# A change to a kernel

A Trainium2 kernel in raw Bass. Each change is traced through the code before it is run; then its result is given, and at the end why.

## The kernel

This version passes the check below. Parts that the changes do not touch are left out, as marked.

~~~python
from contextlib import ExitStack
import concourse.bass as bass
from concourse import mybir
ALU = mybir.AluOpType
ACT = mybir.ActivationFunctionType
AX = mybir.AxisListType
F32 = mybir.dt.float32
F32R = mybir.dt.float32r
U32 = mybir.dt.uint32
P = 128
LN_EPS = 1e-5
FP32_EPS = 1.1920929e-07
def over(ap, axis, shape):
    return ap.unsqueeze(axis).broadcast_to(shape)
def ffn_phase(nc, tag, persist, T, D, E, F, finish):
# ... lines 16 to 26 stand in the diff
    with ExitStack() as ctx:
        def sb(name, shape, dt=F32):
            return ctx.enter_context(nc.sbuf_tensor(tag + name, shape, dt))
        def sem(name):
            return nc.alloc_semaphore(tag + name)
        xn = sb("xn", [P, GT, D])
        xTh, xTl = sb("xTh", [P, 4 * P], F32R), sb("xTl", [P, 4 * P], F32R)
# ... lines 34 to 36 left out
        beats, ties = sb("beats", [P, GT * E, E]), sb("ties", [P, GT * E, E])
# ... lines 38 to 41 left out
        ends = sb("ends", [P, 5, E])
        posf = sb("posf", [P, 2 * GT])
        sidx = sb("sidx", [P, 2 * GT], U32)
        gidx = sb("gidx", [P, 2 * GT], U32)
        pos_all = sb("pos_all", [P, GROUPS * 2 * GT])
        comb_all = sb("comb_all", [P, GROUPS * 2 * GT])
        past = sb("past", [1, NT, E])
# ... lines 49 to 55 stand in the diff
        ysb = sb("ysb", [P, 2, 2, D])
        yg = sb("yg", [P, 2, GT, D])
        xw = sb("xw", [P, 2, D])
        settled = sb("settled", [P, 2])
        bst, mv = sb("bst", [P, GT, 6]), sb("mv", [P, GT, 2])
# ... lines 61 to 72 stand in the diff
        logits_ready, logits_done = sem("logits_ready"), sem("logits_done")
        shifted, exp_done = sem("shifted"), sem("exp_done")
        mask_done, ranks_ready = sem("mask_done"), sem("ranks_ready")
        chain = sem("chain")
        slots_done, experts_done = sem("slots_done"), sem("experts_done")
        scattered = sem("scattered")
        io_go = sem("io_go")
# ... lines 80 to 86 left out
        LINKS = 27
        def cut(start, size):
            return slice(start, start + size) if isinstance(start, int) else bass.ds(start, size)
        def pe_three(out, ah, al, bh, bl, first=True, last=True):
            nc.tensor.matmul(out, ah, bh, start=first, stop=False)
            nc.tensor.matmul(out, al, bh, start=False, stop=False)
            return nc.tensor.matmul(out, ah, bl, start=False, stop=last)
# ... lines 94 to 103 stand in the diff
            n = g * NT + j
            pe.wait_ge(xsl_done, n + 1)
            if not (head and j < 2):
                pe.wait_ge(relu_done, n - 1)
            ah, al, w = xsh[:, j % 2, :], xsl[:, j % 2, :], bass.ds(e * F, F)
            pe_three(psG[:, j % 2, :], ah, al, WgH[:, w], WgL[:, w]).then_inc(gate_ready, 1)
            if not (head and j < 1):
                pe.wait_ge(hid_done, n)
            pe_three(psU[:, 0, :], ah, al, WuH[:, w], WuL[:, w]).then_inc(up_ready, 1)
        def pe_hidT(pe, g, j, head):
            n = g * NT + j
            pe.wait_ge(hid_done, n + 1)
            if not (head and j < 2):
                pe.wait_ge(hl_done, n - 1)
            for f in range(FS):
                i = nc.tensor.transpose(psH[:, j % 2, f * P:f * P + P], h[:, j % 2, f * P:f * P + P], ident[:, :])
            i.then_inc(hidT, 1)
        def pe_down(pe, g, j, e, head):
# ... lines 122 to 132 stand in the diff
            nc.scalar.activation(xsh[:, j % 2, :], psT[:, 0, 0:P], ACT.Copy).then_inc(xsh_done, 1)
        def act_relu(act, g, j, head):
            n = g * NT + j
            act.wait_ge(gate_ready, n + 1)
            if not (head and j < 2):
                act.wait_ge(hid_done, n - 1)
            nc.scalar.activation(rg[:, j % 2, :], psG[:, j % 2, :], ACT.Relu).then_inc(relu_done, 1)
        def act_hh(act, g, j, head):
            n = g * NT + j
            act.wait_ge(hidT, n + 1)
            if not (head and j < 2):
                act.wait_ge(down_ready, n - 1)
            nc.scalar.activation(hh[:, j % 2, :], psH[:, j % 2, :], ACT.Copy).then_inc(hh_done, 1)
        def act_y(act, g, j, head):
            pair = j // 2
            act.wait_ge(down_ready, g * NT + j + 1)
# ... lines 149 to 154 stand in the diff
                                    ALU.subtract).then_inc(xsl_done, 1)
        def dve_hid(dve, g, j, head):
            n = g * NT + j
            dve.wait_ge(relu_done, n + 1)
            dve.wait_ge(up_ready, n + 1)
            if not (head and j < 2):
                dve.wait_ge(hidT, n - 1)
            nc.vector.tensor_tensor(h[:, j % 2, :], rg[:, j % 2, :], psU[:, 0, :], ALU.mult).then_inc(hid_done, 1)
        def dve_hl(dve, g, j):
            dve.wait_ge(hh_done, g * NT + j + 1)
            nc.vector.tensor_tensor(hl[:, j % 2, :], psH[:, j % 2, :], hh[:, j % 2, :].bitcast(F32),
                                    ALU.subtract).then_inc(hl_done, 1)
        def sp_load(sp, g, pair, head):
            q = g * PAIRS + pair
            here = (g & 1) * PAIRS + pair
# ... lines 170 to 187 stand in the diff
        def dve_norm(dve, g, start):
            if not start:
                dve.wait_ge(scattered, g * 16 * IN_FLIGHT)
            for t in range(GT):
                k = cut(g * GT + t, 1)
                i = nc.vector.tensor_scalar(xn[:, t:t + 1, :], X[:, k, :], stats[:, k, 0:1], rstd[:, k],
                                            ALU.subtract, ALU.mult)
            i.then_inc(norm_done, 1)
        def pe_normT(pe, g, c, start):
# ... lines 197 to 203 left out
            for t in range(4):
                i = nc.tensor.transpose(psR[:, 0, t * P:t * P + P], xn[:, 4 * c + t, :], ident[:, :])
            i.then_inc(normT, 1)
        def act_xTh(act, g, c):
            act.wait_ge(normT, QC * g + c + 1)
            nc.scalar.activation(xTh[:, :], psR[:, 0, :], ACT.Copy).then_inc(xTh_done, 1)
        def dve_xTl(dve, g, c):
            dve.wait_ge(xTh_done, QC * g + c + 1)
            nc.vector.tensor_tensor(xTl[:, :], psR[:, 0, :], xTh[:, :].bitcast(F32), ALU.subtract).then_inc(xTl_done, 1)
        def pe_logits(pe, g, c):
            pe.wait_ge(xTl_done, QC * g + c + 1)
            for t in range(4):
                k = slice(t * P, t * P + P)
                i = pe_three(psR[:, 0, t * E:t * E + E], xTh[:, k], xTl[:, k], WrH[:, :], WrL[:, :])
# ... lines 218 to 225 left out
        def along(row):
            return over(red[:, row, :], 2, (P, GT, E))
        def flat(t):
            return t[:, :, :].rearrange("p t e -> p (t e)")
        def dve_route(dve, g, step):
            count = [(0, 1, 4, 9, 16, 19, 24, 25, LINKS)[step]]
            upto = (0, 1, 4, 9, 16, 19, 24, 25, LINKS)[step + 1]
            def link(ins):
                count[0] += 1
                ins.then_inc(chain, 1)
                dve.wait_ge(chain, g * LINKS + count[0])
            if step == 0:
                dve.wait_ge(logits_done, QC * g + QC)
                link(nc.vector.tensor_reduce(red[:, 0, :], lg[:, :, :], AX.X, ALU.max))
                nc.vector.tensor_tensor(lg[:, :, :], lg[:, :, :], along(0), ALU.subtract).then_inc(shifted, 1)
            elif step == 1:
                dve.wait_ge(exp_done, g + 1)
                link(nc.vector.tensor_reduce(red[:, 1, :], ex[:, :, :], AX.X, ALU.add))
                link(nc.vector.reciprocal(red[:, 2, :], red[:, 1, :]))
                link(nc.vector.tensor_tensor(lg[:, :, :], ex[:, :, :], along(2), ALU.mult))
            elif step == 2:
                mine = over(flat(lg), 2, (P, GT * E, E))
                for t in range(GT):
                    other, k = lg[:, t:t + 1, :].broadcast_to((P, E, E)), slice(t * E, t * E + E)
# ... lines 250 to 256 stand in the diff
                count[0] += 1
                dve.wait_ge(mask_done, g + 1)
                dve.sem_inc(chain, 1)
            elif step == 3:
                for r, (pick, place) in enumerate(((pick1, 0.0), (pick2, 1.0))):
                    link(nc.vector.scalar_tensor_tensor(out=flat(pick), in0=flat(rank), scalar=place, in1=flat(lg),
                                                        op0=ALU.is_equal, op1=ALU.mult))
                    link(nc.vector.tensor_reduce(red[:, 3 + r, :], pick[:, :, :], AX.X, ALU.add))
                link(nc.vector.tensor_tensor(red[:, 5, :], red[:, 3, :], red[:, 4, :], ALU.add))
                link(nc.vector.tensor_scalar(red[:, 6, :], red[:, 5, :], FP32_EPS, None, ALU.add))
# ... lines 267 to 270 left out
            elif step == 4:
                dve.wait_ge(ranks_ready, g + 1)
                link(nc.vector.tensor_scalar(ends[:, 0, :], psR[:, 0, 256:256 + E], P / 2 - 0.5, 1.0 / P,
                                             ALU.add, ALU.mult))
                link(nc.vector.tensor_scalar(ends[:, 1, :], ends[:, 0, :], MAGIC, -MAGIC, ALU.add, ALU.add))
                link(nc.vector.tensor_tensor_scan(out=ends[:, 2, :], data0=persist["one8"][:, :], data1=ends[:, 1, :],
                                                  initial=0.0, op0=ALU.mult, op1=ALU.add))
            elif step == 5:
                link(nc.vector.tensor_tensor(ends[:, 3, :], ends[:, 2, :], ends[:, 1, :], ALU.subtract))
                link(nc.vector.tensor_scalar(ends[:, 4, :], ends[:, 3, :], float(P), gbase[:, 0:1], ALU.mult, ALU.add))
                link(nc.vector.tensor_tensor(slot[:, :, :], psR[:, 0, 0:GT * E].rearrange("p (t e) -> p t e", e=E),
                                             over(ends[:, 4, :], 1, (P, GT, E)), ALU.add))
# ... lines 283 to 286 left out
                for r, pick in enumerate((pick1, pick2)):
                    i = nc.vector.tensor_reduce(posf[:, r * GT:r * GT + GT], pick[:, :, :], AX.X, ALU.add)
                link(i)
            elif step == 6:
                nc.vector.tensor_copy(sidx[:, :], posf[:, :]).then_inc(slots_done, 1)
                nc.vector.tensor_scalar(pos_all[:, cut(g * 2 * GT, 2 * GT)], posf[:, :], 1.0, None, ALU.mult)
                link(nc.vector.tensor_scalar(gbase[:, :], gbase[:, :], -1.0, float(NT * P), ALU.mult, ALU.add))
            else:
                link(nc.vector.tensor_tensor(past[:, :, :], jt[:, :, :], over(ends[0:1, 2, :], 1, (1, NT, E)), ALU.is_ge))
                link(nc.vector.tensor_reduce(pastn[:, :], past[:, :, :], AX.X, ALU.add))
# ... lines 297 to 309 left out
        def pool_scatter(pool, g, start):
            pool.wait_ge(slots_done, g + 1)
            if not start:
                pool.wait_ge(scattered, g * 16 * IN_FLIGHT)
                pool.wait_ge(xsT, (g - 1) * NT + 1)
            pool.sem_inc(scatter_go, 1)
            for r in (0, 1):
                for t in range(GT):
                    k = r * GT + t
                    pool.indirect_dma_start(xsort, bass.IndirectOffsetOnAxis(ap=sidx[:, k:k + 1], axis=0),
# ... lines 320 to 323 left out
        def pool_gather(pool, g):
            pool.wait_ge(gidx_done, g + 1)
            for b in (0, 1):
                pool.wait_ge(y_stored[b], 16 * (PAIRS // 2) * (g + 1))
            pool.sem_inc(gather_go, 1)
            for t in range(GT):
                for r in (0, 1):
                    k = r * GT + t
                    pool.indirect_dma_start(yg[:, r, t, :], None, ysort,
                                            bass.IndirectOffsetOnAxis(ap=gidx[:, k:k + 1], axis=0))\
                        .then_inc(gathered[t // 4], 16)
        def dve_combine(dve, g, t):
# ... lines 336 to 340 left out
            nc.vector.scalar_tensor_tensor(out=xw[:, t % 2, :], in0=yg[:, 0, t, :], scalar=comb_all[:, cut(c, 1)],
                                           in1=X[:, k, :].rearrange("p t d -> p (t d)"),
                                           op0=ALU.mult, op1=ALU.add).then_inc(half_added, 1)
# ... lines 344 to 346 left out
            nc.vector.scalar_tensor_tensor(out=X[:, k, :].rearrange("p t d -> p (t d)"), in0=yg[:, 1, t, :],
                                           scalar=comb_all[:, cut(c + GT, 1)], in1=xw[:, t % 2, :],
                                           op0=ALU.mult, op1=ALU.add).then_inc(x_done, 1)
# ... lines 350 to 354 left out
            dve.wait_ge(bst_done, 2 * g + 2)
            nc.vector.tensor_copy(settled[:, :], bst[:, 0, 0:2])
            for t in range(GT):
                i = nc.vector.bn_aggr(mv[:, t, :], bst[:, t, :])
            i.then_inc(mv_done, 1)
            dve.wait_ge(mv_done, g + 1)
            nc.vector.tensor_scalar(stats[:, cut(g * GT, GT), :], mv[:, :, :], 1.0, None, ALU.mult)
# ... lines 362 to 367 stand in the diff
                        pe_xsT(pe, g, j + 1)
                    else:
# ... lines 370 to 385 stand in the diff
                        (pe_normT(pe, g + 1, c // 2, False) if c % 2 == 0 else pe_logits(pe, g + 1, c // 2))
                    if j == AT_RANKS:
                        pe_ranks(pe, g + 1)
        def act_group(act, g, first, last, held):
            for j in range(NT):
                if j < NT - 1:
                    act_xsh(act, g, j + 1)
                elif not last:
# ... lines 394 to 397 left out
                elif not first:
# ... lines 399 to 401 left out
                elif not first:
                    act_y(act, g - 1, NT - 2 + j, False)
                if not last:
# ... lines 405 to 409 left out
        def dve_group(dve, g, first, last, held):
            for j in range(NT):
                if j < NT - 1:
                    dve_xsl(dve, g, j + 1)
                elif not last:
                    dve_xsl(dve, g + 1, 0)
                dve_hid(dve, g, j, first)
                if j >= 1:
# ... lines 418 to 423 stand in the diff
                        dve_norm(dve, g + 1, False)
                    if 0 <= c < 2 * QC:
                        (dve_xTl(dve, g + 1, c // 2) if c % 2 == 0 else dve_logits(dve, g + 1, c // 2))
                    if AT_SOFTMAX <= j < AT_SOFTMAX + 4:
                        dve_route(dve, g + 1, j - AT_SOFTMAX)
                    if AT_RANKS <= j < AT_RANKS + 4:
# ... lines 430 to 435 left out
                    if j == NT - 1 and not finish:
                        dve_stats(dve, g - 1)
        def pool_group(pool, g, first, last, held):
            if not first:
                pool_gather(pool, g - 1)
            if not last:
# ... lines 442 to 455 stand in the diff
            sp.wait_ge(x_done, GT * (g + 1))
            sp.dma_start(persist["out"][:, cut(g * GT, GT), :], X[:, cut(g * GT, GT), :]).then_inc(out_done, 16)
        def over_groups(eng, body):
            held = {}
            body(eng, 0, True, False, held)
            with eng.Fori(1, GROUPS - 1) as g:
                body(eng, g, False, False, held)
            body(eng, GROUPS - 1, False, True, held)
        end = GROUPS - 1
# ... lines 465 to 471 stand in the diff
                sp.wait_ge(y_stored[b], 16 * (PAIRS // 2) * GROUPS)
            if finish:
                sp_out(sp, end)
                sp.wait_ge(out_done, 16 * GROUPS)
        @block.tensor
        def _(pe):
# ... lines 478 to 483 left out
            pe_hidT(pe, end, NT - 1, False)
            for j in (NT - 2, NT - 1):
                pe_down(pe, end, j, pe_expert(pe, end, j), False)
        @block.scalar
        def _(act):
# ... lines 489 to 493 left out
            act_hh(act, end, NT - 1, False)
            for j in (NT - 2, NT - 1):
                act_y(act, end, j, False)
        @block.vector
        def _(dve):
            nc.vector.memset(gbase[:, :], 0.0)
            nc.vector.tensor_scalar(mask[:, 0:GT * E], persist["ident"][:, 0:GT * E], 0.0, None, ALU.mult)
            dve_norm(dve, 0, True)
            for c in range(QC):
                dve_xTl(dve, 0, c)
                dve_logits(dve, 0, c)
            for step in range(8):
                dve_route(dve, 0, step)
# ... lines 507 to 512 stand in the diff
            if not finish:
                dve_stats(dve, end)
        @block.gpsimd
        def _(pool):
            pool.wait_ge(persist["cleared"][0], 16 * persist["FILLS"])
            pool.wait_ge(persist["cleared"][1], 3 * 16 * persist["FILLS"])
            pool_scatter(pool, 0, True)
            over_groups(pool, pool_group)
            pool_gather(pool, end)
def moe_constants(nc, tag, persist, ins, T, D, E, F, first):
    X, stats = persist["X"], persist["stats"]
    W = E * F
    TILES = T // P
    with ExitStack() as ctx:
        raw = [ctx.enter_context(nc.sbuf_tensor(tag + f"raw{k}", [P, W], F32)) for k in range(3)]
        wr = ctx.enter_context(nc.sbuf_tensor(tag + "wr", [P, E], F32))
        bst = ctx.enter_context(nc.sbuf_tensor(tag + "bst0", [P, TILES, 6], F32))
        in_w = [ctx.enter_context(nc.semaphore(tag + f"in_w{k}")) for k in range(3)]
        in_x = [ctx.enter_context(nc.semaphore(tag + f"in_x{k}")) for k in range(4)]
        in_wr = ctx.enter_context(nc.semaphore(tag + "in_wr"))
        high = ctx.enter_context(nc.semaphore(tag + "high"))
        bst_ready = ctx.enter_context(nc.semaphore(tag + "bst_ready"))
        made = ctx.enter_context(nc.semaphore(tag + "made"))
        tri = ctx.enter_context(nc.sbuf_tensor(tag + "tri", [P, P], F32))
# ... lines 537 to 543 stand in the diff
        def _(sp):
            sp.dma_start(wr[:, :], ins["WrT"]).then_inc(in_wr, 16)
            for k in range(4 if first else 0):
                sp.dma_start(X[:, k * Q:k * Q + Q, :], persist["x"][:, k * Q:k * Q + Q, :]).then_inc(in_x[k], 16)
            for k in range(3):
                sp.dma_start(raw[k][:, :], ins[pairs[k][2]]).then_inc(in_w[k], 16)
        @block.gpsimd
        def _(pool):
            ident, later, jti = persist["ident"], persist["later"], persist["jti"]
            nc.gpsimd.iota(jti[:, :, :], pattern=[[1, NT], [0, E]], base=0, channel_multiplier=0).then_inc(made, 1)
            nc.gpsimd.memset(ident[:, :], 0.0)
            nc.gpsimd.memset(tri[:, :], 1.0)
            nc.gpsimd.memset(persist["one8"][:, :], 1.0)
            nc.gpsimd.memset(later[:, :, :], 1.0).then_inc(made, 1)
            pool.wait_ge(made, 2)
            nc.gpsimd.affine_select(out=ident[:, :], in_=ident[:, :], compare_op=ALU.not_equal, fill=1.0,
# ... lines 560 to 569 stand in the diff
                part = rows[half * NT * P:(half + 1) * NT * P, :].rearrange("(p r) d -> p (r d)", p=P)
                for k in range(persist["FILLS"]):
                    act.dma_start(part[:, k * ZC:k * ZC + ZC], persist["zero"][:, :]).then_inc(signal, 16)
            if first:
                act.wait_ge(zeroed, 1)
                clear(persist["xsort"], 0, persist["cleared"][0])
            act.wait_ge(in_wr, 16)
# ... lines 577 to 583 stand in the diff
                clear(persist["ysort"], 1, persist["cleared"][1])
            act.wait_ge(made, 3)
            nc.scalar.activation(persist["before"][:, :], tri[:, :], ACT.Copy)
        @block.vector
        def _(dve):
            if first:
                nc.vector.memset(persist["zero"][:, :].bitcast(U32), 0).then_inc(zeroed, 1)
# ... lines 591 to 593 left out
            dve.wait_ge(made, 1)
            nc.vector.tensor_copy(persist["jt"][:, :, :], persist["jti"][:, :, :])
            dve.wait_ge(high, 1)
            nc.vector.tensor_tensor(persist["WrL"][:, :], wr[:, :], persist["WrH"][:, :].bitcast(F32), ALU.subtract)
            for k in range(4 if first else 0):
                dve.wait_ge(in_x[k], 16)
                for t in range(k * Q, k * Q + Q):
                    i = nc.vector.bn_stats(bst[:, t, :], X[:, t, :])
                i.then_inc(bst_ready, 1)
                dve.wait_ge(bst_ready, k + 1)
                for t in range(k * Q, k * Q + Q):
# ... lines 605 to 612 stand in the diff
    with ExitStack() as ctx:
        v = ctx.enter_context(nc.sbuf_tensor(tag + "v", [P, TILES], F32))
        r = ctx.enter_context(nc.sbuf_tensor(tag + "r", [P, TILES], F32))
        q = ctx.enter_context(nc.sbuf_tensor(tag + "q", [P, TILES], F32))
        link = ctx.enter_context(nc.semaphore(tag + "link"))
        block = ctx.enter_context(nc.Block(tag + "norm"))
        LINKS = 6
# ... lines 620 to 625 left out
        def _(dve):
            def root(n, out):
# ... lines 628 to 635 left out
                nc.vector.scalar_tensor_tensor(out=out, in0=v[:, :], scalar=1.5, in1=q[:, :],
                                               op0=ALU.add, op1=ALU.mult).then_inc(link, 1)
                dve.wait_ge(link, n * LINKS + 6)
            nc.vector.tensor_scalar(v[:, :], stats[:, :, 1], LN_EPS, None, ALU.add).then_inc(link, 1)
            root(0, rstd[:, :])
            if inner:
# ... lines 642 to 646 left out
                nc.vector.tensor_scalar(v[:, :], r[:, :], FP32_EPS, None, ALU.add).then_inc(link, 1)
                root(1, persist["rmsin"][:, :])
def attention_constants(nc, persist, ins):
    A = persist["attn"]
    D = ins["mixA"].shape[0]
    with ExitStack() as ctx:
        raw = ctx.enter_context(nc.sbuf_tensor("aw_raw", [P, 4 * P], F32))
# ... lines 654 to 659 left out
        high = ctx.enter_context(nc.semaphore("aw_high"))
# ... lines 661 to 665 left out
        def _(sp):
            sp.dma_start(raw[:, :], ins["wproj"]).then_inc(raw_in, 16)
            sp.dma_start(woT[:, :], ins["woT"]).then_inc(loaded, 16)
            sp.dma_start(A["mixA"][:, :], ins["mixA"]).then_inc(loaded, 16)
            sp.dma_start(A["lam"][:, :], ins["lambdas"]).then_inc(lam_in, 16)
            for n in ("mixB", "wv", "w1", "w2", "b2", "w_in", "w_out", "slam", "lm", "lmT", "compress", "publish", "expand"):
                sp.dma_start(A[n][:, :], ins[n]).then_inc(loaded, 16)
            sp.wait_ge(loaded, 16 * 15)
        @block.scalar
        def _(act):
            act.wait_ge(raw_in, 16)
            nc.scalar.activation(A["wpH"][:, :], raw[:, :], ACT.Copy).then_inc(high, 1)
# ... lines 678 to 684 left out
        def _(dve):
# ... lines 686 to 698 left out
            dve.wait_ge(high, 1)
            nc.vector.tensor_tensor(A["wpL"][:, :], raw[:, :], A["wpH"][:, :].bitcast(F32), ALU.subtract)
            dve.wait_ge(lam_in, 16)
            nc.vector.tensor_scalar(A["oml"][:, :], A["lam"][:, :], -1.0, 1.0, ALU.mult, ALU.add)
# ... lines 703 to 711 left out
def attention_phase(nc, persist, T, BATCH):
    A = persist["attn"]
    X, stats, rstd, ident = persist["X"], persist["stats"], persist["rstd"], persist["ident"]
    rmsin = persist["rmsin"]
    D, DH = 128, A["DH"]
# ... lines 717 to 723 left out
    with ExitStack() as ctx:
        def sb(name, shape, dt=F32):
            return ctx.enter_context(nc.sbuf_tensor("at_" + name, shape, dt))
        def sem(name):
            return ctx.enter_context(nc.semaphore("at_" + name))
# ... lines 729 to 794 left out
        def half(h):
            return slice(h * H, h * H + H)
        def tile_cols(t):
            return slice(t * P, t * P + P)
        def xtiles(b):
            return slice(b * TT, b * TT + TT) if isinstance(b, int) else bass.ds(b * TT, TT)
        def xtile(b, t):
            return slice(b * TT + t, b * TT + t + 1) if isinstance(b, int) else bass.ds(b * TT + t, 1)
        def pe_xT(pe, b, q, h, start):
# ... lines 804 to 806 left out
            for t in range(4):
                i = nc.tensor.transpose(psS[:, h, tile_cols(t)], xn[:, 4 * h + t, :], ident[:, :])
# ... lines 809 to 848 left out
        def act_base(act, b, q, h):
            act.wait_ge(base_ready, 2 * b + h + 1)
            nc.scalar.activation(base[:, q, 4 * h:4 * h + 4, :].rearrange("p t d -> p (t d)"), psM[:, :],
                                 ACT.Copy).then_inc(base_done, 1)
# ... lines 853 to 866 left out
        def pe_row(pe, b, g):
# ... lines 868 to 873 left out
            for t in range(4):
                i = nc.tensor.transpose(psM[0:R + 1, tile_cols(t)], A["mpad"][:, TT * m + 4 * h + t, :], ident[:, :])
            i.then_inc(row_ready, 1)
        def act_xT(act, b, q, h, start):
# ... lines 878 to 881 left out
            nc.scalar.activation(xnT[:, half(h)], psS[:, h, :], ACT.Copy, accum_out=rsum[:, h:h + 1]).then_inc(xT_done, 1)
            if h == 0 and not start:
                act.wait_ge(proj_ready, 8 * b)
            nc.scalar.activation(xnTh[:, half(h)], psS[:, h, :], ACT.Copy).then_inc(xTh_done, 1)
        def act_proj(act, b, k, start):
# ... lines 887 to 889 left out
            nc.scalar.activation(projh[0:R, k % 2, :], psS[0:R, k % 2, :], ACT.Copy).then_inc(projh_done, 1)
# ... lines 891 to 899 left out
        def act_row(act, b, q, g):
            m, h = group(g)
            act.wait_ge(row_ready, 4 * b + g + 1)
            nc.scalar.activation(A["Q"][R:R + 1, q, m, half(h)], psM[R:R + 1, :], ACT.Copy).then_inc(row_done, 1)
        def dve_y(dve, b, q, start):
            if not start:
                dve.wait_ge(r1_ready, b)
            for t in range(TT):
                k = xtile(b, t)
                i = nc.vector.tensor_scalar(Y[:, t:t + 1, :], X[:, k, :], stats[:, k, 0:1], rstd[:, k],
                                            ALU.subtract, ALU.mult)
            i.then_inc(y_done, 1)
            dve.wait_ge(y_done, b + 1)
            nc.vector.tensor_tensor(X[:, xtiles(b), :], X[:, xtiles(b), :], Y[:, :, :], ALU.add).then_inc(xr_done, 1)
# ... lines 914 to 918 left out
        def pool_xTl(pool, b, q, h):
            pool.wait_ge(xTh_done, 2 * b + h + 1)
            nc.gpsimd.tensor_tensor(xnTl[:, half(h)], xnT[:, half(h)], xnTh[:, half(h)].bitcast(F32),
                                    ALU.subtract).then_inc(xTl_done, 1)
        def dve_proj(dve, b, q, k):
# ... lines 924 to 926 left out
            nc.vector.scalar_tensor_tensor(out=A[side][0:R, q, m, half(h)], in0=projh[0:R, k % 2, :].bitcast(F32),
                                           scalar=A["sgn" + side][0:R, :], in1=psS[0:R, h, :],
                                           op0=ALU.mult, op1=ALU.add).then_inc(proj_done, 1)
# ... lines 930 to 933 left out
        def dve_ema(dve, b, start):
# ... lines 935 to 939 left out
            nc.vector.tensor_tensor_scan(out=ssmT[:, :], data0=A["lam"][:, 0:1].broadcast_to((P, SEQ)),
                                         data1=ema_in[:, :], initial=0.0, op0=ALU.mult, op1=ALU.add).then_inc(ema_done, 1)
        def dve_r1(dve, b, q):
            n = [RCH * b]
            def link(ins):
                n[0] = n[0] + 1
                ins.then_inc(rchain, 1)
                dve.wait_ge(rchain, n[0])
# ... lines 948 to 955 left out
            link(nc.vector.tensor_scalar(col[0:64, 1:2], col[0:64, 0:1], 1.0, None, ALU.add))
# ... lines 957 to 963 left out
        def dve_r2(dve, b, q):
            n = [RCH * b + 5]
            def link(ins):
                n[0] = n[0] + 1
                ins.then_inc(rchain, 1)
                dve.wait_ge(rchain, n[0])
            dve.wait_ge(r2_ready, b + 1)
            nc.vector.tensor_copy(acol[:, :], psS[0:NL, 1, 8:9])
            link(nc.vector.tensor_tensor(p3[:, 0:3], psS[:, 1, 0:3], A["b2"][:, :], ALU.add))
            link(nc.vector.tensor_reduce(p3[:, 4:5], p3[:, 0:3], AX.X, ALU.max))
            nc.vector.tensor_scalar(p3[:, 0:3], p3[:, 0:3], p3[:, 4:5], None, ALU.subtract).then_inc(r2_shift, 1)
# ... lines 975 to 977 left out
            link(nc.vector.tensor_tensor(pl[:, q, 0:1], p3[:, 1:2], p3[:, 2:3], ALU.add))
            nc.vector.scalar_tensor_tensor(out=pl[:, q, 1:2], in0=pl[:, q, 0:1], scalar=-1.0, in1=A["slam"][:, :],
                                           op0=ALU.mult, op1=ALU.mult).then_inc(r2_done, 1)
        def dve_r3(dve, b, q):
            dve.wait_ge(r3_ready, b + 1)
            dve.wait_ge(ema_done, b + 1)
            nc.vector.scalar_tensor_tensor(out=ssmT[:, SEQ - 1:SEQ], in0=psS[:, 1, 16:17], scalar=p3[:, 2:3],
                                           in1=ssmT[:, SEQ - 1:SEQ], op0=ALU.mult, op1=ALU.add).then_inc(r3_done, 1)
# ... lines 986 to 1029 left out
        def dve_mix(dve, b, q, t):
# ... lines 1031 to 1039 left out
            nc.vector.scalar_tensor_tensor(out=O[:, t, :], in0=psM[:, 0:D], scalar=coef[:, t, 0:1],
                                           in1=base[:, q, t, :], op0=ALU.mult, op1=ALU.add).then_inc(mchain, 1)
            dve.wait_ge(mchain, n + 3)
            nc.vector.scalar_tensor_tensor(out=O[:, t, :], in0=psM[:, D + 1:2 * D + 1], scalar=coef[:, t, 1:2],
                                           in1=O[:, t, :], op0=ALU.mult, op1=ALU.add).then_inc(o_done, 1)
        def dve_ms(dve, b):
            dve.wait_ge(sq_done, TT * b + TT)
            nc.vector.tensor_scalar(ms[:, :], ss[:, :], 1.0 / D, FP32_EPS, ALU.mult, ALU.add).then_inc(ms_done, 1)
# ... lines 1048 to 1056 left out
        def pe_bus(pe, b, k):
# ... lines 1058 to 1061 left out
            else:
# ... lines 1063 to 1065 left out
                elif k == 2:
# ... lines 1067 to 1070 left out
        def dve_bus(dve, b, k):
            dve.wait_ge(bus_ready, 4 * b + k + 1)
            if k == 0:
                i = nc.vector.tensor_scalar(busc[:, 0:1], psM[:, 0:1], ybus[:, :], 1.0 / SEQ, ALU.add, ALU.mult)
            elif k == 1:
# ... lines 1076 to 1079 left out
        def dve_x(dve, b):
# ... lines 1081 to 1083 left out
            nc.vector.tensor_tensor(O[:, :, :], X[:, k, :], O[:, :, :], ALU.add).then_inc(xa_done, 1)
            dve.wait_ge(xa_done, 2 * b + 1)
            dve.wait_ge(bus_ready, 4 * b + 4)
            nc.vector.tensor_tensor(O[:, :, :], O[:, :, :], psM[:, 0:D].unsqueeze(1).broadcast_to((P, TT, D)),
                                    ALU.add).then_inc(xa_done, 1)
# ... lines 1089 to 1099 left out
        def pe_turn(pe, b, q, first, last):
            for u in range(UNITS):
# ... lines 1102 to 1109 left out
                if not last:
# ... lines 1111 to 1127 left out
            if not last:
                for g in range(4):
                    pe_row(pe, b + 1, g)
        def act_turn(act, b, q, first, last):
            for u in range(UNITS):
# ... lines 1133 to 1135 left out
                if not last:
# ... lines 1137 to 1147 left out
            if not last:
                for g in range(4):
                    act_row(act, b + 1, 1 - q, g)
        def dve_turn(dve, b, q, first, last):
            for u in range(UNITS):
# ... lines 1153 to 1156 left out
                if not last:
# ... lines 1158 to 1179 left out
                if not last and u >= 8:
# ... lines 1181 to 1183 left out
        def pool_turn(pool, b, q, first, last):
            if not last:
# ... lines 1186 to 1197 left out
        end, eq = BATCH - 1, (BATCH - 1) % 2
        block = ctx.enter_context(nc.Block("at_block"))
        @block.tensor
        def _(pe):
# ... lines 1202 to 1215 left out
            for t in range(TT):
                pe_mix(pe, end, eq, t)
            for k in range(4):
                pe_bus(pe, end, k)
        @block.scalar
        def _(act):
# ... lines 1222 to 1232 left out
            for t in range(TT):
                act_sq(act, end, t)
        @block.vector
        def _(dve):
# ... lines 1237 to 1248 left out
            for t in range(TT):
                dve_mix(dve, end, eq, t)
            dve_ms(dve, end)
            dve_o2(dve, end)
            for k in range(3):
                dve_bus(dve, end, k)
            dve_x(dve, end)
        @block.gpsimd
        def _(pool):
# ... lines 1258 to 1260 left out
            pool_rr(pool, end)
def program(nc, ins, out):
    T, D = ins["x"].shape
    E = ins["WrT"].shape[1]
    F = ins["WgT"].shape[1] // E
    BATCH = ins["batches"]
# ... lines 1267 to 1269 left out
    with ExitStack() as ctx:
        def sb(name, shape, dt=F32, where=None):
            return (where or ctx).enter_context(nc.sbuf_tensor(name, shape, dt))
        persist = {
# ... lines 1274 to 1277 left out
            "ident": sb("ident", [P, P]),
# ... lines 1279 to 1281 left out
        GROUPS = 4
        GT = TILES // GROUPS
        NT = 2 * GT + E - 1
        NT += NT % 2
        NT += 2 * (NT // 2 % 2)
        slots = 2 * NT * P
        persist["GROUPS"], persist["GT"], persist["NT"], persist["ZC"] = GROUPS, GT, NT, 640
        persist["xsort"] = nc.dram_tensor("xsort", (slots, D), F32, kind="Internal").ap()
        persist["ysort"] = nc.dram_tensor("ysort", (slots, D), F32, kind="Internal").ap()
        persist["zero"] = sb("zero", [P, persist["ZC"]])
        persist["cleared"] = [ctx.enter_context(nc.semaphore(f"cleared{k}")) for k in (0, 1)]
# ... lines 1293 to 1303 stand in the diff
                moe_constants(nc, tag, persist, ins, T, D, E, F, first)
                norm_phase(nc, tag, persist, T, False)
                with nc.cleanup_on_exit():
                    ffn_phase(nc, tag, persist, T, D, E, F, not first)
        moe("ffn1_", True)
        with ExitStack() as here:
            A = {"DH": DH}
            for n in ("mixA", "mixB", "wv", "w1", "w2", "b2", "w_in", "w_out", "slam", "lm", "lmT", "compress",
                      "publish", "expand", "lambdas"):
                A["lam" if n == "lambdas" else n] = sb("a_" + n, list(ins[n].shape), F32, here)
            A["wpH"], A["wpL"] = (sb("a_" + n, [P, 4 * P], F32R, here) for n in ("wpH", "wpL"))
            A["mpad"] = sb("a_mpad", [P, 2 * SEQ // P, 3 * DH + 1], F32, here)
            A["V1"] = sb("a_V1", [P, 2, SEQ // P, DH + 1], F32, here)
            A["half"] = sb("a_half", [P, SEQ // P], F32, here)
            A["ones"] = sb("a_ones", [P, P], F32, here)
            A["Wc"] = sb("a_Wc", [P, 2 * (D + 1)], F32, here)
            A["sgnQ"], A["sgnK"], A["oml"] = (sb("a_" + n, [P, 1], F32, here) for n in ("sgnQ", "sgnK", "oml"))
            A["Q"], A["K"] = (sb("a_" + n, [P, 2, 2, SEQ], F32R, here) for n in ("Q", "K"))
# ... lines 1322 to 1326 left out
def kernel(**inputs):
# ... lines 1328 to 1333 left out
    E, F, D = g["L0_ffn_Wg"].shape
    B, S, _ = g["L0_attn_x"].shape
    def rows(a):
        return np.broadcast_to(a, (128, a.size))
    arrays = {
        "x": g["L0_attn_x"].reshape(B * S, D),
        "WrT": g["L0_ffn_Wr"].T,
        "WgT": g["L0_ffn_Wg"].transpose(2, 0, 1).reshape(D, E * F),
        "WuT": g["L0_ffn_Wu"].transpose(2, 0, 1).reshape(D, E * F),
        "WdT": g["L0_ffn_Wd"].reshape(E, D, F // 128, 128).transpose(3, 0, 2, 1).reshape(128, E * F // 128 * D),
# ... lines 1344 to 1350 left out
        "b2": rows(g["L0_attn_router_b2"]),
        "w_in": rows(g["L0_attn_w_norm_in"]),
        "w_out": rows(g["L0_attn_w_norm_out"]),
        "slam": rows(g["L0_attn_slr_lam"].reshape(1)),
# ... lines 1355 to 1362 left out
    ins = {k: nc.dram_tensor("in_" + k, v.shape, mb.dt.from_np(v.dtype), kind="ExternalInput").ap() for k, v in arrays.items()}
# ... lines 1364 to 1368 left out
~~~

## The check

Each version is built for the chip and then run in the instruction-level simulator with its race detector on. The run must end, and the outputs must be finite and agree with the reference within bounds. A version can fail by a data race, a semaphore race, a deadlock, NaN or inf, wrong values, a read of memory that it has not written, or a refusal by the build. The simulator fills memory that was never written with NaN and refuses most reads of bytes that still belong to an earlier tile.

## Change 1, to the kernel above

~~~diff
--- before.py
+++ after.py
@@ -16,11 +16,12 @@
     X, rstd, stats = persist["X"], persist["rstd"], persist["stats"]
     ident = persist["ident"]
     WrH, WrL, later = persist["WrH"], persist["WrL"], persist["later"]
-    WgH, WgL, WuH, WuL, WdH, WdL = (persist[n] for n in ("WgH", "WgL", "WuH", "WuL", "WdH", "WdL"))
+    WgH, WgL, WuH, WuL, Wd = (persist[n] for n in ("WgH", "WgL", "WuH", "WuL", "Wd"))
     before, ones_r, jt = persist["before"], persist["ones_r"], persist["jt"]
     xsort, ysort = persist["xsort"], persist["ysort"]
     GROUPS, GT, NT = persist["GROUPS"], persist["GT"], persist["NT"]
     FS = F // P
+    AHEAD = 4
     PAIRS = NT // 2
     IN_FLIGHT = 2 * GT
     MAGIC = 1.5 * 2.0 ** 23
@@ -49,7 +50,7 @@
         pastn = sb("pastn", [1, NT])
         expert = sb("expert", [1, GROUPS * NT], U32)
         gbase = sb("gbase", [P, 1])
-        xs = sb("xs", [P, 2, 2, D])
+        xs = sb("xs", [P, AHEAD, 2, D])
         xsh, xsl = sb("xsh", [P, 2, P], F32R), sb("xsl", [P, 2, P], F32R)
         rg, h = sb("rg", [P, 2, F]), sb("h", [P, 2, F])
         hh, hl = sb("hh", [P, 2, F], F32R), sb("hl", [P, 2, F], F32R)
@@ -61,12 +62,12 @@
         def bank(name, n=1):
             return ctx.enter_context(nc.psum_tensor(tag + name, [P, n, 512], F32))
         psG, psU, psH, psT, psY, psR = bank("psG", 2), bank("psU"), bank("psH", 2), bank("psT"), bank("psY"), bank("psR")
-        xs_in = [sem("xs_in0"), sem("xs_in1")]
+        xs_in = [sem(f"xs_in{k}") for k in range(AHEAD)]
         xsT, xsh_done, xsl_done = sem("xsT"), sem("xsh_done"), sem("xsl_done")
         gate_ready, up_ready = sem("gate_ready"), sem("up_ready")
         relu_done, hid_done = sem("relu_done"), sem("hid_done")
         hidT, hh_done, hl_done = sem("hidT"), sem("hh_done"), sem("hl_done")
-        down_ready, y_copied = sem("down_ready"), sem("y_copied")
+        down_ready, y_copied, y_summed = sem("down_ready"), sem("y_copied"), sem("y_summed")
         y_stored = [sem("y_stored0"), sem("y_stored1")]
         norm_done = sem("norm_done")
         normT, xTh_done, xTl_done = sem("normT"), sem("xTh_done"), sem("xTl_done")
@@ -94,10 +95,10 @@
         def pe_xsT(pe, g, j):
             n, pair = g * NT + j, j // 2
             if j % 2 == 0:
-                pe.wait_ge(xs_in[pair % 2], 16 * (g * (PAIRS // 2) + pair // 2 + 1))
+                pe.wait_ge(xs_in[pair % AHEAD], 16 * (g * (PAIRS // AHEAD) + pair // AHEAD + 1))
             if not (isinstance(n, int) and n == 0):
                 pe.wait_ge(xsl_done, n)
-            nc.tensor.transpose(psT[:, 0, 0:P], xs[:, pair % 2, j % 2, :], ident[:, :]).then_inc(xsT, 1)
+            nc.tensor.transpose(psT[:, 0, 0:P], xs[:, pair % AHEAD, j % 2, :], ident[:, :]).then_inc(xsT, 1)
         def pe_expert(pe, g, j):
             return pe.value_load(expert[0:1, cut(g * NT + j, 1)], min_val=0, max_val=E - 1)
         def pe_up(pe, g, j, e, head):
@@ -122,11 +123,15 @@
             n = g * NT + j
             pe.wait_ge(hl_done, n + 1)
             if not (head and j < 1):
-                pe.wait_ge(y_copied, n)
+                pe.wait_ge(y_summed, n)
             for f in range(FS):
-                k, w = slice(f * P, f * P + P), bass.ds(e * F + f * P, P)
-                i = pe_three(psY[:, 0, 0:D], hh[:, j % 2, k], hl[:, j % 2, k], WdH[:, w], WdL[:, w],
-                             f == 0, f == FS - 1)
+                k, w = slice(f * P, f * P + P), e * (2 * F) + f * 2 * D
+                if f == FS - 1:
+                    nc.tensor.matmul(psY[:, 0, 0:D], hl[:, j % 2, k], Wd[:, bass.ds(w, D)], start=False, stop=False)
+                i = nc.tensor.matmul(psY[:, 0, 0:2 * D], hh[:, j % 2, k], Wd[:, bass.ds(w, 2 * D)],
+                                     start=f == 0, stop=f == FS - 1)
+                if f < FS - 1:
+                    nc.tensor.matmul(psY[:, 0, 0:D], hl[:, j % 2, k], Wd[:, bass.ds(w, D)], start=False, stop=False)
             i.then_inc(down_ready, 1)
         def act_xsh(act, g, j):
             act.wait_ge(xsT, g * NT + j + 1)
@@ -149,6 +154,11 @@
             if j % 2 == 0 and not (head and j < 4):
                 act.wait_ge(y_stored[pair % 2], 16 * (g * (PAIRS // 2) + pair // 2))
             nc.scalar.activation(ysb[:, pair % 2, j % 2, :], psY[:, 0, 0:D], ACT.Copy).then_inc(y_copied, 1)
+        def dve_ysum(dve, g, j):
+            pair = j // 2
+            dve.wait_ge(y_copied, g * NT + j + 1)
+            nc.vector.tensor_tensor(ysb[:, pair % 2, j % 2, :], psY[:, 0, D:2 * D], ysb[:, pair % 2, j % 2, :],
+                                    ALU.add).then_inc(y_summed, 1)
         def dve_xsl(dve, g, j):
             dve.wait_ge(xsh_done, g * NT + j + 1)
             nc.vector.tensor_tensor(xsl[:, j % 2, :], psT[:, 0, 0:P], xsh[:, j % 2, :].bitcast(F32),
@@ -170,18 +180,17 @@
             rows = xsort.rearrange("(t p) d -> p t d", p=P)[:, cut(2 * here, 2), :]
             if pair == 0:
                 sp.wait_ge(scattered, (g + 1) * 16 * IN_FLIGHT)
-            if not (head and pair < 2):
-                sp.wait_ge(xsT, 2 * q - 2)
+            if not (head and pair < AHEAD):
+                sp.wait_ge(xsT, 2 * q - 2 * AHEAD + 2)
             sp.sem_inc(io_go, 1)
-            sp.dma_start(xs[:, pair % 2, :, :], rows)\
-                .then_inc(xs_in[pair % 2], 16)
+            sp.dma_start(xs[:, pair % AHEAD, :, :], rows).then_inc(xs_in[pair % AHEAD], 16)
         def sp_store(sp, g, pair):
             q = g * PAIRS + pair
             here = (g & 1) * PAIRS + pair
             rows = ysort.rearrange("(t p) d -> p t d", p=P)[:, cut(2 * here, 2), :]
             if pair == 0 and not (isinstance(g, int) and g < 2):
                 sp.wait_ge(gidx_done, g)
-            sp.wait_ge(y_copied, 2 * q + 2)
+            sp.wait_ge(y_summed, 2 * q + 2)
             sp.sem_inc(io_go, 1)
             sp.dma_start(rows, ysb[:, pair % 2, :, :])\
                 .then_inc(y_stored[pair % 2], 16)
@@ -250,7 +259,8 @@
                     nc.vector.tensor_tensor(beats[:, k, :], other, mine[:, k, :], ALU.is_gt)
                     i = nc.vector.tensor_tensor(ties[:, k, :], other, mine[:, k, :], ALU.is_equal)
                 link(i)
-                link(nc.vector.tensor_tensor(ties[:, :, :], ties[:, :, :], later[:, :, :], ALU.mult))
+                by_tile = ties[:, :, :].rearrange("p (t e) j -> p t e j", e=E)
+                link(nc.vector.tensor_tensor(by_tile, by_tile, over(later[:, :, :], 1, (P, GT, E, E)), ALU.mult))
                 link(nc.vector.tensor_tensor(beats[:, :, :], beats[:, :, :], ties[:, :, :], ALU.add))
                 link(nc.vector.tensor_reduce(flat(rank), beats[:, :, :], AX.X, ALU.add))
                 nc.vector.tensor_scalar(mask[:, GT * E:], flat(rank), 1.5, None, ALU.is_lt).then_inc(mask_done, 1)
@@ -362,6 +372,9 @@
         AT_CHUNK, AT_SOFTMAX, AT_RANKS = 2, 2 + 2 * QC, 2 + 2 * QC + 6
         AT_COMBINE = NT - GT - 2
         def pe_group(pe, g, first, last, held):
+            e = {}
+            if not first:
+                e[-2], e[-1] = (pe_expert(pe, g - 1, j) for j in (NT - 2, NT - 1))
             for j in range(NT):
                 if not (last and j == NT - 1):
                     if j < NT - 1:
@@ -370,16 +383,18 @@
                         pe_xsT(pe, g + 1, 0)
                 if j == 0:
                     pe.wait_ge(experts_done, g + 1)
-                e = pe_expert(pe, g, j)
-                pe_up(pe, g, j, e, first)
+                    e[0] = pe_expert(pe, g, 0)
+                pe_up(pe, g, j, e[j], first)
+                if j < NT - 1:
+                    e[j + 1] = pe_expert(pe, g, j + 1)
                 if j >= 1:
                     pe_hidT(pe, g, j - 1, first)
                 elif not first:
-                    pe_hidT(pe, g - 1, NT - 1 + 0, False)
+                    pe_hidT(pe, g - 1, NT - 1, False)
                 if j >= 2:
-                    pe_down(pe, g, j - 2, pe_expert(pe, g, j - 2), first)
+                    pe_down(pe, g, j - 2, e[j - 2], first)
                 elif not first:
-                    pe_down(pe, g - 1, NT - 2 + j, pe_expert(pe, g - 1, NT - 2 + j), False)
+                    pe_down(pe, g - 1, NT - 2 + j, e[j - 2], False)
                 if not last:
                     c = j - AT_CHUNK
                     if 0 <= c < 2 * QC:
@@ -418,6 +433,10 @@
                     dve_hl(dve, g, j - 1)
                 elif not first:
                     dve_hl(dve, g - 1, NT - 1)
+                if j >= 2:
+                    dve_ysum(dve, g, j - 2)
+                elif not first:
+                    dve_ysum(dve, g - 1, NT - 2 + j)
                 if not last:
                     c = j - AT_CHUNK
                     if j == 0:
@@ -442,14 +461,15 @@
                 pool_scatter(pool, g + 1, False)
         def sp_group(sp, g, first, last, held):
             for pair in range(PAIRS):
-                if pair < PAIRS - 1:
-                    sp_load(sp, g, pair + 1, first)
-                elif not last:
-                    sp_load(sp, g + 1, 0, False)
+                if pair < PAIRS - AHEAD + 1:
+                    sp_load(sp, g, pair + AHEAD - 1, first)
                 if pair >= 1:
                     sp_store(sp, g, pair - 1)
                 elif not first:
                     sp_store(sp, g - 1, PAIRS - 1)
+            if not last:
+                for pair in range(AHEAD - 1):
+                    sp_load(sp, g + 1, pair, False)
             if finish and not first:
                 sp_out(sp, g - 1)
         def sp_out(sp, g):
@@ -465,7 +485,8 @@
         block = ctx.enter_context(nc.Block(tag + "block"))
         @block.sync
         def _(sp):
-            sp_load(sp, 0, 0, True)
+            for pair in range(AHEAD - 1):
+                sp_load(sp, 0, pair, True)
             over_groups(sp, sp_group)
             sp_store(sp, end, PAIRS - 1)
             for b in (0, 1):
@@ -507,6 +528,8 @@
             dve_xsl(dve, 0, 0)
             over_groups(dve, dve_group)
             dve_hl(dve, end, NT - 1)
+            for j in (NT - 2, NT - 1):
+                dve_ysum(dve, end, j)
             dve_gidx(dve, end)
             for t in range(GT):
                 dve_combine(dve, end, t)
@@ -537,7 +560,11 @@
         ones0 = ctx.enter_context(nc.sbuf_tensor(tag + "ones0", [P, P], F32))
         GT, NT, ZC = persist["GT"], persist["NT"], persist["ZC"]
         zeroed = ctx.enter_context(nc.semaphore(tag + "zeroed"))
-        pairs = [("WgH", "WgL", "WgT"), ("WuH", "WuL", "WuT"), ("WdH", "WdL", "WdT")]
+        both = persist["Wd"][:, :].rearrange("p (k c d) -> p k c d", c=2, d=D)
+        pairs = [(persist["WgH"][:, :], persist["WgL"][:, :], "WgT"), (persist["WuH"][:, :], persist["WuL"][:, :], "WuT"),
+                 (both[:, :, 0, :], both[:, :, 1, :], "WdT")]
+        def whole(k):
+            return raw[k][:, :].rearrange("p (k d) -> p k d", d=D) if k == 2 else raw[k][:, :]
         Q = TILES // 4
         block = ctx.enter_context(nc.Block(tag + "setup"))
         @block.sync
@@ -560,10 +587,10 @@
                                     base=0, pattern=[[-1, P]], channel_multiplier=1)
             nc.gpsimd.affine_select(out=tri[:, :], in_=tri[:, :], compare_op=ALU.is_gt, fill=0.0,
                                     base=0, pattern=[[1, P]], channel_multiplier=-1)
-            nc.gpsimd.affine_select(out=later[:, :, :].rearrange("p (t e) j -> p t e j", e=E),
-                                    in_=later[:, :, :].rearrange("p (t e) j -> p t e j", e=E),
+            nc.gpsimd.affine_select(out=later[:, :, :],
+                                    in_=later[:, :, :],
                                     compare_op=ALU.is_gt, fill=0.0, base=0,
-                                    pattern=[[0, GT], [1, E], [-1, E]], channel_multiplier=0).then_inc(made, 1)
+                                    pattern=[[1, E], [-1, E]], channel_multiplier=0).then_inc(made, 1)
         @block.scalar
         def _(act):
             def clear(rows, half, signal):
@@ -577,7 +604,7 @@
             nc.scalar.activation(persist["WrH"][:, :], wr[:, :], ACT.Copy).then_inc(high, 1)
             for k in range(3):
                 act.wait_ge(in_w[k], 16)
-                nc.scalar.activation(persist[pairs[k][0]][:, :], raw[k][:, :], ACT.Copy).then_inc(high, 1)
+                nc.scalar.activation(pairs[k][0], whole(k), ACT.Copy).then_inc(high, 1)
             if first:
                 clear(persist["xsort"], 1, persist["cleared"][1])
                 clear(persist["ysort"], 0, persist["cleared"][1])
@@ -605,8 +632,7 @@
                     nc.vector.bn_aggr(stats[:, t, :], bst[:, t, :])
             for k in range(3):
                 dve.wait_ge(high, k + 2)
-                nc.vector.tensor_tensor(persist[pairs[k][1]][:, :], raw[k][:, :],
-                                        persist[pairs[k][0]][:, :].bitcast(F32), ALU.subtract)
+                nc.vector.tensor_tensor(pairs[k][1], whole(k), pairs[k][0].bitcast(F32), ALU.subtract)
 def norm_phase(nc, tag, persist, T, inner):
     stats, rstd = persist["stats"], persist["rstd"]
     TILES = T // P
@@ -1293,11 +1319,12 @@
         persist["FILLS"] = NT * D // persist["ZC"]
         def moe(tag, first):
             with ExitStack() as here:
-                for n in ("WgH", "WgL", "WuH", "WuL", "WdH", "WdL"):
+                for n in ("WgH", "WgL", "WuH", "WuL"):
                     persist[n] = sb(tag + n, [P, E * F], F32R, here)
+                persist["Wd"] = sb(tag + "Wd", [P, 2 * E * F], F32R, here)
                 persist["WrH"], persist["WrL"] = (sb(tag + n, [P, E], F32R, here) for n in ("WrH", "WrL"))
                 persist["before"], persist["ones_r"] = (sb(tag + n, [P, P], F32R, here) for n in ("before", "ones_r"))
-                persist["later"] = sb(tag + "later", [P, GT * E, E], F32, here)
+                persist["later"] = sb(tag + "later", [P, E, E], F32, here)
                 persist["one8"] = sb(tag + "one8", [P, E], F32, here)
                 persist["jt"] = sb(tag + "jt", [1, NT, E], F32, here)
                 persist["jti"] = sb(tag + "jti", [1, NT, E], mybir.dt.int32, here)
~~~

### Trace

**Step 1. The diff, in order.**
- Weights: WdH and WdL become one `Wd`; `AHEAD = 4`.
- `xs` goes from 2 to 4 pair slots.
- `xs_in` becomes four semaphores; `y_summed` is new.
- `pe_xsT`: slot and wait count go by AHEAD.
- `pe_down`: one 2·D-wide matmul with hh and one D-wide matmul with hl per f, into psY; it waits on y_summed.
- `dve_ysum`: adds psY columns D:2D to ysb.
- `sp_load`, `sp_store`: new slot, wait and signal.
- `later` shrinks to [P, E, E] and is broadcast over tiles.
- `pe_group`: expert registers are kept in a dict.
- `dve_group`: ysum for tile j-2.
- `sp_group`: loads run three pairs ahead; loads of group g+1 move after the pair loop. The prologue loads three pairs; the DVE tail gains two ysums.
- Setup: `both`, `whole`, and the `later` select pattern.
- `moe`: allocations of Wd and later.

**Step 2. Sizes.** `dve_route` uses `ident[:, 0:GT * E]` with a 128-wide ident, so GT·E is at most 128. Tiles are handled four at a time over QC chunks. `ZC` is 640 with `FILLS = NT * D // ZC`; D = 128 makes FILLS whole when NT is a multiple of 5. With E = 8 (the name `one8`) and GT = 16, NT is 32 + 7 = 39, then 40; PAIRS = 20 and FILLS = 8. That is consistent with AT_COMBINE = 40 - 16 - 2 = 22 following AT_RANKS = 16. For any GT that is a multiple of 4 with E = 8, 2·GT + 7 rounds up to a multiple of 8, so PAIRS is a multiple of 4. Numbers below use NT = 40, PAIRS = 20.

**Step 3. Space.** xs grows from 2048 to 4096 bytes per partition. later falls from 128·8·4 = 4096 to 256. Wd has the bytes of WdH plus WdL. The net is a decrease.

**Step 4. xs slots.** Does a load overwrite a slot that the transpose still reads? Pair q lands on the slot of pair q-4, whose tiles are 2q-8 and 2q-7. `sp.wait_ge(xsT, 2 * q - 2 * AHEAD + 2)` is 2q-6, which counts tile 2q-7. That is exact. The xs_in count: residue 0 takes pairs 0, 4, 8, 12, 16, five per group, matching `PAIRS // AHEAD` = 5. With 20 divisible by 4, slots continue cleanly between groups.

**Step 5. psY arithmetic.** For f = 0 the wide matmul has start set and covers columns 0..255. The Trainium skill's PSUM page says start clears written-bits over the bank and the write sets them on the output's columns, so later matmuls add. Columns 0:D hold hh·WdH + hl·WdH and D:2D hold hh·WdL. With FS of 2 or more, the early hl matmul at the last f adds to set bits; the last instruction issued is the wide one, which carries down_ready. For FS = 1 the hl matmul would come before the start and be lost; F is not printed, so this stays unweighted.

**Step 6. ysum.** act_y writes ysb and increments y_copied; dve_ysum waits for n+1, reads one PSUM input and one SBUF input, and writes ysb. pe_down of the next tile waits `y_summed, n`, so psY is not rewritten before the add. ScalarE's next psY read needs the next down_ready, which follows that wait. The bank has no overlap.

**Step 7. Weight split and later.** `both` views Wd as (k c d); the ScalarE copy writes c = 0 and the subtract writes c = 1 after high. The offset e·2F + f·2D matches e·F columns doubled when D = 128 = P. later is one [E, E] mask, the same for every tile; the old select had step 0 over t. Values agree.

**Step 8. Expert registers.** e[0] is read after experts_done; e[j+1] is read in the same group; e[-2] and e[-1] are reloaded at the next group's start from group g-1. pe_down at j = 0 and 1 uses e[-2], e[-1]; at j ≥ 2 it uses e[j-2]. Each is set before use.

**Step 9. SP order, first trips.** Prologue: loads 0, 1, 2 of group 0. Pair 0: load 3. Pair 1: load 4 (waits xsT ≥ 2), store 0 (waits y_summed ≥ 2). Store 0 needs tile 1's down, issued by PE at j = 3. Before it PE issues xsT for tile 4 (pair 2), already loaded. A middle trip, pair 10: load 13, then store 9, waiting for tile 19, whose down is at j = 21; PE first needs pair 11 at j = 21 (tile 22), already issued. This progresses.

**Step 10. SP order at the group's end.** Pair 16 satisfies `pair < PAIRS - AHEAD + 1` (17) and loads pair 19, then stores 15. Pairs 17, 18, 19 only store 16, 17, 18. Only then comes
`for pair in range(AHEAD - 1): sp_load(sp, g + 1, pair, False)`.
So the load of (g+1, pair 0) stands behind the store of pair 18. Does that store need PE work which itself needs the load?
- Store 18 in group 0: q = 18, `sp.wait_ge(y_summed, 2 * q + 2)` = 38, so tile 37 must be summed.
- `dve_ysum(dve, g, j - 2)` does tile 37 at DVE's j = 39, after y_copied 38, which needs down_ready 38.
- PE issues `pe_down(pe, g, j - 2, ...)` for tile 37 at j = 39.
- At j = 39 PE's first call is `pe_xsT(pe, g + 1, 0)`, before pe_up, pe_hidT and pe_down.
- It waits xs_in[0] ≥ 16·(1·5 + 0 + 1) = 96. Group 0's pairs 0, 4, 8, 12, 16 give 80; the missing 16 come only from the load of pair 0 of group 1.

**Step 11. Is there another way out?** The only issuer for xs_in is sp_load, on the SP queue. The only place that loads pair 0 of group 1 is the line after the pair loop. `wait_ge` on SP precedes it in program order, and PE's wait precedes tile 37's down. The old sp_group issued that load at pair 19 before store 18, so it lacked the cycle. DVE and ScalarE cannot advance y_summed past 37 without down_ready 38. The cycle closes: SP waits on tile 37, tile 37 waits on PE, PE waits on SP's load. It does not depend on timing and occurs already in group 0.

**Step 12. Weighing.** Steps 3 to 8 leave no fault on the printed lines apart from the unprinted FS case. Step 10 is certain on every schedule and comes in the first FFN phase, before any output exists. The forecast is a hang at the end of group 0: SP on y_summed ≥ 38 and PE on xs_in[0] ≥ 96.

Verdict before the run: it deadlocks (chance of passing: 3 in 100).

### Result

The version deadlocked.

~~~text
DeadlockException: Deadlock detected!
simulate(): machine quiescent with 7 timeline(s) still parked — deadlock:
  Core 0: DVE waits for ACT, ACT waits for PE, PE waits for SP, SP waits for DVE.
  The program has branches, so an instruction said to be still to come may never run.
  Core 0: DVE is stuck at I-12556 (TensorTensor, kernel.py:164): ffn1_xsh_done (Sem120) is 40 and must be >= 41. ACT I-10878 (Activation, kernel.py:138) would add 1, but ACT is stuck at it; 79 more instructions would add to it.
  Core 0: ACT is stuck at I-10878 (Activation, kernel.py:138): ffn1_xsT (Sem119) is 40 and must be >= 41. PE I-4048 (Matmult, kernel.py:101) would add 1, but comes 1 instruction after I-4047, where PE is stuck; 79 more instructions would add to it.
  Core 0: PE is stuck at I-4047 (EventSemaphore, just before kernel.py:101): ffn1_xs_in0 (Sem115) is 80 and must be >= 96. SP I-432 (DMACopy, kernel.py:186) would add 16, but comes 3 instructions after I-427, where SP is stuck; 9 more instructions would add to it.
  Core 0: SP is stuck at I-427 (EventSemaphore, just before kernel.py:195): ffn1_y_summed (Sem131) is 37 and must be >= 38. DVE I-12564 (TensorTensor, kernel.py:160) would add 1, but comes 4 instructions after I-12556, where DVE is stuck; 82 more instructions would add to it.
  Core 0: PL is stuck at I-14848 (RegisterAlu, just before kernel.py:342): ffn1_gidx_done (Sem151) is 0 and must be >= 1. DVE I-12905 (TensorScalarPtr, kernel.py:332) would add 1, but comes 67 instructions after I-12556, where DVE is stuck; 2 more instructions would add to it.
~~~

## Trying a fix

Step 10 found this fault: SP's wait for ffn1_y_summed, 37 of 38, is store 18; PE's wait for ffn1_xs_in0, 80 of 96, is tile 0 of group 1, whose load stands after the pair loop. The repair is to issue that load before store 18.

~~~diff
--- before.py
+++ after.py
@@ -464,11 +464,10 @@
                 if pair < PAIRS - AHEAD + 1:
                     sp_load(sp, g, pair + AHEAD - 1, first)
+                elif not last:
+                    sp_load(sp, g + 1, pair + AHEAD - 1 - PAIRS, False)
                 if pair >= 1:
                     sp_store(sp, g, pair - 1)
                 elif not first:
                     sp_store(sp, g - 1, PAIRS - 1)
-            if not last:
-                for pair in range(AHEAD - 1):
-                    sp_load(sp, g + 1, pair, False)
             if finish and not first:
                 sp_out(sp, g - 1)
~~~

Pairs 17, 18 and 19 now load pairs 0, 1 and 2 of the next group before stores 16, 17 and 18. Their xsT waits need tiles 33, 35 and 37, transposed at j = 32, 34 and 36. The new risk is the earlier wait for scattered, but slots_done comes around j = 18, and store 15 already waits for j = 33. Slots and counts stay. A hidden fault in later groups or with FS = 1 remains possible. Chance of passing: 87 in 100.

The patched version passed the check.

The pass confirms the cure on the check; the patched version was not run on a chip. It keeps the four slots and the three-pair lead. Moving only the load of pair 0 of group g+1 ahead of store 18 would also break the cycle. The forecast's j = 18 for `slots_done` rests partly on a left-out line, since the in-loop call of `dve_route` for that step is not printed. In later groups `pool_gather(pool, g - 1)` stands ahead of the scatter on the Pool queue, and the in-loop call that raises `gidx_done` is left out too.

## Why change 1 failed

The deciding rule comes from the code: each queue meets its waits in program order, so a load queued behind a store cannot release an engine that waits for that load before it does the work on which that store depends. Before the change, `sp_group` issued the next group's first load ahead of that store. A chip would hang too; the Trainium skill's page on debugging hangs lists unsatisfiable semaphore waits as a cause. Not run there.

The trace in hindsight. The forecast of a deadlock was right, and steps 10 and 11 decided it. Step 10 follows tile 37 through PE's `pe_down`; the message's edge runs through DVE, parked at `dve_xsl` before `dve_ysum`. Both orders stand in the code and lead from the same wait of SP to the same wait of PE. One detail is false: step 2 places `ident[:, 0:GT * E]` in `dve_route`, but the printed line stands in the `@block.vector` body, next to the memset of `gbase`; the bound on GT·E drawn from it holds, and the verdict does not rest on it. GT = 16 and NT = 40 in step 2 were inferred from partly unprinted shapes; the counts of 40 and 80 bear out NT = 40, and GT = 16 follows from it given E = 8 and chunks of four tiles. Step 5 and the try left FS = 1 open because F is not printed as a number. The printed shapes give it: `act_relu` writes `rg[:, j % 2, :]`, F wide, from `psG[:, j % 2, :]`, 512 wide, so F = 512 and FS = 4, and that case does not arise.

To carry over. When the prefetch depth or the order of loads and stores on a queue changes, run the issuing queue through the group boundary: check that each load of the next group is issued before any store whose wait needs engines that will already be waiting for that load.
